# A change to a kernel

A Trainium2 kernel in raw Bass. Each change is traced through the code before it is run; then its result is given, and at the end why.

## The inputs

From the reference program:

~~~python
kernel_name = 'mk_seq_preln_d1_jaxref_r4_84cfb2'
~~~

The reference program's inputs, by name, type and shape:

~~~text
L0_attn_x: float32 [16, 512, 256]
L0_attn_qkv_w: float32 [256, 768]
L0_attn_qkv_b: float32 [768]
L0_attn_proj_w: float32 [256, 256]
L0_attn_proj_b: float32 [256]
L0_attn_norm1_g: float32 [256]
L0_attn_norm1_b: float32 [256]
L0_attn_norm2_g: float32 [256]
L0_attn_norm2_b: float32 [256]
L0_attn_fc1_w: float32 [256, 1024]
L0_attn_fc1_b: float32 [1024]
L0_attn_fc2_w: float32 [1024, 256]
L0_attn_fc2_b: float32 [256]
L0_ffn_alpha: float32 []
L0_ffn_w_gate: float32 [256, 8]
L0_ffn_b_gate: float32 [8]
L0_ffn_W1m: float32 [256, 1024]
L0_ffn_b1m: float32 [1024]
L0_ffn_W2m: float32 [1024, 256]
L0_ffn_b2m: float32 [256]
L0_ffn_W1e: float32 [8, 256, 1024]
L0_ffn_b1e: float32 [8, 1024]
L0_ffn_W2e: float32 [8, 1024, 256]
L0_ffn_b2e: float32 [8, 256]
~~~

## The kernel

This version passes the check below. Parts that the changes do not touch are left out, as marked.

~~~python
from contextlib import ExitStack
import concourse.bass as bass
from concourse import mybir
P = 128
EPS = 1e-5
N_POOL = 22
class Plan:
    def __init__(self):
        self.ops, self.count, self.per, self.stage, self.final = [], {}, {}, None, {}
    def op(self, engine, kind, index, make, waits=(), dma=False, apart=False):
        if kind is not None:
            self.per[kind] = self.per.get(kind, 0) + (16 if dma else 1)
            assert (kind, index) not in self.count, (kind, index)
            self.count[(kind, index)] = self.per[kind]
        self.ops.append((self.stage, engine, kind, make, list(waits), 16 if dma else 1, apart))
    def emit(self, name, engine, sems, row_of, last=False):
        for stage, eng, kind, make, waits, amount, apart in self.ops:
            if eng != name or stage not in row_of:
                continue
            row = row_of[stage]
            least = {}
            for w in waits:
# ... lines 23 to 36 left out
    def __init__(self, runs):
        self.runs = runs
def before(kind, index):
    return ((kind, index), Back(1))
def beside(kind, index):
    return ((kind, index), Back(-1))
def build(nc, x, qkv_w, qkv_b, proj_w, proj_b, g1, b1, g2, b2, fc1_w, fc1_b, fc2_w, fc2_b,
          alpha, w_gate, b_gate, W1m, b1m, W2m, b2m, W1e, b1e, W2e, b2e, out):
    f32, f32r, u32 = mybir.dt.float32, mybir.dt.float32r, mybir.dt.uint32
    ALU, ACT, AX = mybir.AluOpType, mybir.ActivationFunctionType, mybir.AxisListType
    ROWS, T, D = x.shape
    HID = fc1_w.shape[1]
    E = w_gate.shape[1]
    KD, KH, NT = D // P, HID // P, T // P
    HD, RAD = 16, 7
    HS = 4
    QB = P // HS
    NB = T // QB
    KW = 48
    G = 2
    UB = NB // 2
    NP_ = UB // 2
    LEFT = 8
    ZW = LEFT + T + 26
    NCH = 3 * KH
    NX = 2 * KH
    RING = 4
    with ExitStack() as ctx:
        def sb(name, shape, dt=f32):
            return ctx.enter_context(nc.sbuf_tensor(name, shape, dt))
        def pair(name, shape):
            return [sb(f"{name}_hi", shape, f32r), sb(f"{name}_lo", shape, f32r)]
# ... lines 69 to 73 left out
        wm2 = pair("wm2", [P, KH, D])
        CW = KD * P + D
        raw = sb("raw", [P, RING, CW])
        wx = pair("wx", [P, RING, CW])
        xin = sb("xin", [P, NT, D])
        y = sb("y", [P, NT, D])
        sx = sb("sx", [P, NT, D])
        acc = sb("acc", [P, NT, D])
        tm = sb("tm", [P, NT, D])
        zT = pair("zT", [P, KD, ZW])
        z3 = pair("z3", [P, KD, T])
        zf = sb("zf", [P, T])
        kT = sb("kT", [P, ZW])
        qm = sb("qm", [P, 2, UB, HS * QB])
        kb = sb("kb", [P, 2, UB, G * KW])
        vb = sb("vb", [P, NB // 2, KD * G, P])
        pr = sb("pr", [P, 2, 2, G, 4, 64])
        pT = sb("pT", [P, G, NP_, P])
        smax = sb("smax", [P, 2, UB * G])
        rinv = sb("rinv", [P, 4, 2, G, 4])
        hf = sb("hf", [P, 3, T])
        hr = pair("hr", [P, 2, T])
        ident = sb("ident", [P, P])
        band = sb("band", [P, KW])
        hmask = sb("hmask", [P, HS])
        one = sb("one", [1, 1])
        ones = one[:, :].to_broadcast([1, P])
        keep = sb("keep", [P, 3])
        bv = sb("bv", [P, D])
        bproj = sb("bproj", [P, D])
        bfc2 = sb("bfc2", [P, D])
        b2all = sb("b2all", [E + 1, D])
        NSM = E * KH + 2 * KH + 2 * KD + 4 * KD
        small = pT[0:NSM, 0, 0, :]
        smallT = sb("smallT", [P, NSM])
        wg = sb("wg", [P, KD, E])
        bg = sb("bg", [1, E])
        iota = sb("iota", [1, E])
        mhalf = sb("mhalf", [P, 2 * NT])
        st = sb("st", [P, NT, 6])
        mv = sb("mv", [P, 3, NT, 2])
        ve = sb("ve", [P, 2 * NT])
        rs = sb("rs", [P, 4 * NT])
        msum = sb("msum", [P, KD])
        lg = sb("lg", [1, E])
        m8 = sb("m8", [1, 8])
        idx = sb("idx", [1, 8], u32)
        idf = sb("idf", [1, 2])
        tw = sb("tw", [1, 4])
        al = sb("al", [1, 2])
        NR = 3 * E + 3
        rrow = sb("rrow", [1, NR])
        bc = sb("bc", [P, NR])
        cb = sb("cb", [E + 1, 1])
        b1x = sb("b1x", [P, 2, KH])
        b1t = sb("b1t", [P, KH, E])
        psB = ctx.enter_context(nc.psum_tensor("psB", [P, 4, 512], f32))
        psA = ctx.enter_context(nc.psum_tensor("psA", [P, 4, 512], f32))
# ... lines 132 to 138 left out
        def three(eng, dst, a, b, start, stop):
            for n, (u, v) in enumerate(((0, 0), (0, 1), (1, 0))):
                last = eng.matmul(dst, a[u], b[v], start=start and n == 0, stop=stop and n == 2)
            return last
        freed = {b: None for b in range(4)}
        def use(bank, readers):
            freed[bank] = readers
        def bankwait(bank):
            return [(("bank", bank), Back(1))] if freed[bank] is None else list(freed[bank])
        def ffn_weights(n):
            s, e, m = n % RING, n // KH, n % KH
            def load1(sp, row, s=s, e=e, m=m):
                ex = regs[e]
                return sp.dma_start(raw[:, s, 0:KD * P].rearrange("p (k n) -> p k n", k=KD),
                                    W1e[bass.ds(ex, 1), :, m * P:(m + 1) * P].rearrange("a (k p) n -> p (a k) n", p=P))
            def load2(sp, row, s=s, e=e, m=m):
                ex = regs[e]
                return sp.dma_start(raw[:, s, KD * P:], W2e[bass.ds(ex, 1), m * P:(m + 1) * P, :].rearrange("a p n -> p (a n)"))
            free = [("w_hi", n - RING), ("w_lo", n - RING)] if n >= RING else [before("w_hi", NX - RING + n), before("w_lo", NX - RING + n)]
            op("sp", f"raw{s}", (n, 0), load1, free, dma=True)
            op("sp", f"raw{s}", (n, 1), load2, dma=True)
        def ffn_split(n):
            s = n % RING
            free = ("down", KH + n - RING) if n >= RING else before("down", NCH - RING + n)
            op("pool", "w_hi", n, lambda g, r, s=s: g.tensor_scalar(wx[0][:, s, :], raw[:, s, :], 1.0, 0.0, ALU.mult, ALU.add),
               [(f"raw{s}", (n, 1)), free], apart=True)
            op("pool", "w_lo", n, lambda g, r, s=s: g.tensor_tensor(wx[1][:, s, :], raw[:, s, :], wx[0][:, s, :].bitcast(f32), ALU.subtract),
               [("w_hi", n)])
        def chunk_weights(m):
            if m < KH:
                return ([[w[:, k, m * P:(m + 1) * P] for w in wm1] for k in range(KD)], [w[:, m, :] for w in wm2])
            s = (m - KH) % RING
            return ([[w[:, s, k * P:(k + 1) * P] for w in wx] for k in range(KD)], [w[:, s, KD * P:] for w in wx])
        def h_split(kinds, m, pos, fpos, up_key, src, func, bias, h_free, t_free):
            op("act", kinds[0], m, lambda a, r: a.activation(hf[:, fpos, :], src, func, bias=bias), [up_key] + t_free)
            op("act", kinds[1], m, lambda a, r: a.activation(hr[0][:, pos, :], hf[:, fpos, :], ACT.Copy),
               [(kinds[0], m)] + h_free)
            op("dve", kinds[2], m, lambda v, r: v.tensor_tensor(hr[1][:, pos, :], hf[:, fpos, :], hr[0][:, pos, :].bitcast(f32), ALU.subtract),
               [(kinds[1], m)])
        def ffn_up(m):
            w1, _ = chunk_weights(m)
            waits = [("z3_lo", 1)] if m == 0 else []
            if m >= KH:
                waits += [("w_lo", m - KH)]
            waits += [("gelu", m - 2)] if m >= 2 else [before("gelu", NCH - 2 + m)]
            def mm(pe, r, m=m):
                for k in range(KD):
                    last = three(pe, psB[:, m % 2, :], w1[k], [z[:, k, :] for z in z3], k == 0, k == KD - 1)
                return last
            op("pe", "up", m, mm, waits)
        SPLIT = 19
        TR3 = 31
        order = [("f", m) for m in range(SPLIT)] + [("m", m) for m in range(KH)] + [("f", m) for m in range(SPLIT, NCH)]
        def ring_free(q, depth, ffn_kind, mlp_kind):
            me, m = order[q]
            prev, n = order[q - depth]
            if me == "m":
                return [(mlp_kind, n)] if prev == "m" else [before(ffn_kind, n)]
            own = [(ffn_kind, m - depth)] if m >= depth else []
            if q < depth:
                return [before(ffn_kind, NCH - depth + q)]
            return [beside(mlp_kind, n)] + own if prev == "m" else [(ffn_kind, n)]
        def hidden_free(q):
            return ring_free(q, 2, "down", "mdown"), ring_free(q, 3, "h_lo", "mh_lo")
        def ffn_hidden(m, q):
            if m < KH:
                bias = smallT[:, oM + m:oM + m + 1]
            else:
                bias = b1x[:, (m - KH) // KH, m % KH:m % KH + 1]
            h_free, t_free = hidden_free(q)
            h_split(("gelu", "h_hi", "h_lo"), m, q % 2, q % 3, ("up", m), psB[:, m % 2, :], ACT.Gelu_apprx_tanh, bias,
                    h_free, t_free + ([("b1x", 1)] if m == KH else []))
        def ffn_down(m, q):
            _, w2 = chunk_weights(m)
            f, j = divmod(m, KH)
            waits = [("h_lo", m)]
            if j == 0:
                waits += [("acc", (f - 1, 1))] if f else [before("acc", (2, 1))]
            def mm(pe, r, j=j, m=m):
                for i in range(NT):
                    a = [h[:, q % 2, i * P:(i + 1) * P] for h in hr]
                    last = three(pe, psB[:, 2 + i // 2, (i % 2) * D:(i % 2 + 1) * D], a, w2,
                                 j == 0 and i % 2 == 0, j == KH - 1 and i % 2 == 1)
                return last
            op("pe", "down", m, mm, waits)
            if j == KH - 1:
                for h in range(2):
                    waits = [("down", m)] + ([("acc", (f - 1, h))] if f else [("acc0", 0)])
                    c = bc[:, 3 * E + f:3 * E + f + 1]
                    sl = acc[:, 2 * h:2 * h + 2, :].rearrange("p i n -> p (i n)")
                    op("dve", "acc", (f, h), lambda v, r, h=h, c=c, sl=sl: v.scalar_tensor_tensor(
                        sl, psB[:, 2 + h, :], c, sl, ALU.mult, ALU.add), waits)
        regs = {}
        def route_load():
            def load(sp, row):
                for e in range(2):
                    regs[e] = sp.value_load(idx[0:1, e:e + 1], min_val=0, max_val=E - 1)
            op("sp", None, None, lambda sp, row: load(sp, row), [("idx", 0)], apart=True)
        def route_bcast():
            b = 0
            def mm(pe, r):
                pe.matmul(psA[:, b, 0:NR], ones, rrow[:, :], start=True, stop=True)
                return pe.matmul(psA[0:E + 1, b, 256:257], rrow[:, 2 * E:3 * E + 1], one[:, :], start=True, stop=True)
            op("pe", "route1", 0, mm, [("rrow", 6), ("bank", b)])
            op("dve", "cb", 0, lambda v, r: v.tensor_copy(cb[:, :], psA[0:E + 1, b, 256:257]),
               [("route1", 0), before("route2", 0)])
            op("dve", "bc", 0, lambda v, r: v.tensor_copy(bc[:, :], psA[:, b, 0:NR]), [before("acc", (2, 1)), before("b1x", 1)])
            use(b, [before("bc", 0)])
            for k in range(2):
                op("dve", "b1t", k, lambda v, r, k=k: v.tensor_tensor(
                    b1t[:, :, :], smallT[:, oE:oE + E * KH].rearrange("p (e c) -> p c e", e=E),
                    bc[:, k * E:(k + 1) * E].unsqueeze(1).to_broadcast([P, KH, E]), ALU.mult),
                   [("bc", 0)] + ([("b1x", 0)] if k else []))
                op("dve", "b1x", k, lambda v, r, k=k: v.tensor_reduce(b1x[:, k, :], b1t[:, :, :], AX.X, ALU.add),
                   [("b1t", k), before("gelu", NCH - 1)])
        def route_bias():
            b = 3
            op("pe", "route2", 0, lambda pe, r: pe.matmul(psA[:, b, 0:D], cb[:, :].to_broadcast([E + 1, P]), b2all[:, :], start=True, stop=True),
               [("cb", 0), ("bank", b)])
            op("dve", "acc0", 0, lambda v, r: v.tensor_tensor(
                acc[:, :, :], sx[:, :, :], psA[:, b, 0:D].unsqueeze(1).to_broadcast([P, NT, D]), ALU.add),
               [("route2", 0), before("store", 0), ("x2", 1)])
            use(b, [before("acc0", 0)])
        def norm_before(kind, i, n):
            return before(kind, (2, i) if i is not None else 2) if n == 1 else \
                (kind, (1 - n // 2, i) if i is not None else 1 - n // 2)
        def stats(n, src, ready):
            for i in range(NT):
                op("dve", "st", (n, i), lambda v, r, i=i: v.bn_stats(st[:, i, :], src[:, i, :]),
                   (ready[i] if i < len(ready) else []) + [norm_before("mv", i, n)])
            for i in range(NT):
                op("dve", "mv", (n, i), lambda v, r, i=i, n=n: v.bn_aggr(mv[:, n, i, :], st[:, i, :]),
                   [("st", (n, i))] + ([before("rstd", n)] if i == 0 else []), apart=True)
        def power(n, adds, free):
            w = len(adds) * NT
            at = (0, 2 * NT, 3 * NT)[n]
            for j, (a_, b_) in enumerate(adds):
                op("pool", "vare", (n, j), lambda g, r, j=j, a_=a_, b_=b_: g.tensor_scalar(
                    ve[:, j * NT:(j + 1) * NT], mv[:, n, :, 1], a_, b_, ALU.mult, ALU.add),
                   [("mv", (n, NT - 1)), norm_before("rstd", None, n)], apart=True)
            op("pool", "rstd", n, lambda g, r: g.tensor_tensor(rs[:, at:at + w], ve[:, 0:w], mhalf[:, 0:w], ALU.pow),
               [("vare", (n, len(adds) - 1))] + free)
            return rs[:, at:at + w]
        def norm1_stats():
            stats(0, xin, [[("xload", 0)]])
        def norm1_power():
            power(0, [(1.0, EPS), (1.0 + EPS, EPS * EPS)], [("y", NT - 1)])
        def norm1_z():
            for i in range(NT):
                op("dve", "z", (0, i), lambda v, r, i=i: v.tensor_scalar(
                    tm[:, i, :], xin[:, i, :], mv[:, 0, i, 0:1], rs[:, NT + i:NT + i + 1], ALU.subtract, ALU.mult),
                   [("rstd", 0), ("tr3", 1)] if i == 0 else [])
        def first_norm1():
# ... lines 292 to 294 left out
            for j, (a_, b_) in enumerate(((1.0, EPS), (1.0 + EPS, EPS * EPS))):
                op("pool", "vare0", j, lambda g, r, j=j, a_=a_, b_=b_: g.tensor_scalar(
                    ve[:, j * NT:(j + 1) * NT], mv[:, 0, :, 1], a_, b_, ALU.mult, ALU.add), [("mv0", NT - 1)], apart=True)
            op("pool", "rstd0", 0, lambda g, r: g.tensor_tensor(rs[:, 0:2 * NT], ve[:, :], mhalf[:, :], ALU.pow), [("vare0", 1)])
            for i in range(NT):
                op("dve", "z0", i, lambda v, r, i=i: v.tensor_scalar(
                    tm[:, i, :], xin[:, i, :], mv[:, 0, i, 0:1], rs[:, NT + i:NT + i + 1], ALU.subtract, ALU.mult),
                   [("rstd0", 0)] if i == 0 else [])
            op("pe", None, None, lambda pe, r: None, [("z0", NT - 1)])
        def norm1_y():
            for i in range(NT):
                op("dve", "y", i, lambda v, r, i=i: v.tensor_scalar(
                    y[:, i, :], xin[:, i, :], mv[:, 0, i, 0:1], rs[:, i:i + 1], ALU.subtract, ALU.mult),
                   [before("sx", 0), before("rstd", 0)] if i == 0 else [])
            op("pool", "yb", 0, lambda g, r: g.tensor_tensor(
                y[:, :, :], y[:, :, :], bproj[:, :].unsqueeze(1).to_broadcast([P, NT, D]), ALU.add), [("y", NT - 1)])
        def transposes(kind, c, bank, waits):
            def mm(pe, r):
                for i in range(NT):
                    last = pe.transpose(psA[:, bank, i * P:(i + 1) * P], tm[:, i, c * P:(c + 1) * P], ident[:, :])
                return last
            op("pe", kind, c, mm, waits + bankwait(bank))
        def split_T(kind, c, bank, src_key, gain, bias, dst, off, free, banks_reader):
            op("act", kind + "_f", c, lambda a, r: a.activation(zf[:, :], psA[:, bank, :], ACT.Identity, bias=bias, scale=gain),
               [src_key, banks_reader])
            use(bank, [(kind + "_f", c)])
            op("act", kind + "_hi", c, lambda a, r: a.activation(dst[0][:, c, off:off + T], zf[:, :], ACT.Copy),
               [(kind + "_f", c)] + free)
            op("dve", kind + "_lo", c, lambda v, r: v.tensor_tensor(
                dst[1][:, c, off:off + T], zf[:, :], dst[0][:, c, off:off + T].bitcast(f32), ALU.subtract),
               [(kind + "_hi", c)])
        def split_plain(kind, c, bank, src_key, dst, off, free, accum=None):
            op("act", kind + "_hi", c, lambda a, r: a.activation(dst[0][:, c, off:off + T], psA[:, bank, :], ACT.Identity, accum_out=accum)
               if accum is not None else a.activation(dst[0][:, c, off:off + T], psA[:, bank, :], ACT.Identity),
               [src_key] + free)
            op("dve", kind + "_lo", c, lambda v, r: v.tensor_tensor(
                dst[1][:, c, off:off + T], psA[:, bank, :], dst[0][:, c, off:off + T].bitcast(f32), ALU.subtract),
               [(kind + "_hi", c)])
            use(bank, [(kind + "_lo", c)])
        def tr1(c):
            transposes("tr1", c, 2 + c, [before("z", (0, NT - 1))])
            zf_free = ("t1_lo", 0) if c else before("t2_lo", 1)
            split_T("t1", c, 2 + c, ("tr1", c), smallT[:, oG1 + c:oG1 + c + 1], smallT[:, oB1 + c:oB1 + c + 1],
                    zT, LEFT, [before("mup", KH - 1)], zf_free)
        def project_qk(c, which, bank):
            col = which * D + c * P
            def mm(pe, r):
                for k in range(KD):
                    last = three(pe, psA[:, bank, :], [w[:, k, col:col + P] for w in wqkv],
                                 [z[:, k, LEFT:LEFT + T] for z in zT], k == 0, k == KD - 1)
                return last
            op("pe", "qk", (c, which), mm, [("t1_lo", 1)] + bankwait(bank))
        def keys(c):
            project_qk(c, 1, 0)
            j = KD + c
            op("act", "kT", c, lambda a, r: a.activation(
                kT[:, LEFT:LEFT + T], psA[:, 0, :], ACT.Identity, bias=smallT[:, oQK + j:oQK + j + 1]),
               [("qk", (c, 1)), ("kb", (1, 1)) if c else before("kb", (3, 1))])
            use(0, [("kT", c)])
            for th in range(2):
                u = 2 * c + th
                for g in range(G):
                    rows = slice(64 * g, 64 * g + 64)
                    first = kT[rows, LEFT - RAD + th * UB * QB:LEFT - RAD + th * UB * QB + 1]
                    win = bass.AP(first.tensor, first.offset, [first.ap[0], [QB, UB], [1, KW]])
                    op("act", "kb", (u, g), lambda a, r, th=th, g=g, rows=rows, win=win: a.activation(
                        kb[rows, th, :, g * KW:(g + 1) * KW], win, ACT.Copy),
                       [("kT", c), ("score", (u - 2, 1)) if c else before("score", (u + 2, 1))])
        def queries(c):
            project_qk(c, 0, 1)
        def query_blocks(u):
            c, th = divmod(u, 2)
            for s in range(HS):
                op("dve", "qm", (u, s), lambda v, r, s=s: v.tensor_scalar(
                    qm[:, th, :, s * QB:(s + 1) * QB],
                    psA[:, 1, th * UB * QB:(th + 1) * UB * QB].rearrange("p (b q) -> p b q", q=QB),
                    smallT[:, oQK + c:oQK + c + 1], hmask[:, s:s + 1], ALU.add, ALU.mult),
                   [("qk", (c, 0)), ("score", (u - 2, 1)) if c else before("score", (u + 2, 1))])
            use(1, [("qm", (u, HS - 1))])
        def values(n):
            bank = 2 + n % 2
            def mm(pe, r):
                for j in range(2):
                    base = LEFT - RAD + (4 * n + j) * QB
                    for k in range(KD):
                        last = three(pe, psA[:, bank, j * D:(j + 1) * D], [z[:, k, base:base + P] for z in zT],
                                     [w[:, k, 2 * D:] for w in wqkv], k == 0, k == KD - 1)
                return last
            op("pe", "val", n, mm, [("t1_lo", 1)] + bankwait(bank))
            for j in range(2):
                i = 2 * n + j
                kc = 0 if i == 0 else 2 if i == NB // 2 - 1 else 1
                for s in range(2):
                    rows = slice(64 * s, 64 * s + 64)
                    op("dve", "vb", (i, s), lambda v, r, i=i, j=j, s=s, rows=rows, kc=kc: v.scalar_tensor_tensor(
                        vb[rows, i, :, 64 * s:64 * s + 64], bv[rows, :].rearrange("p (g n) -> p g n", n=64),
                        keep[rows, kc:kc + 1], psA[rows, bank, j * D:(j + 1) * D].rearrange("p (g n) -> p g n", n=64),
                        ALU.mult, ALU.add),
                       [("val", n), before("av", (3, 1))])
            use(bank, [("vb", (2 * n + 1, 1))])
        def place(j):
            return 2 * (j % 2) + j // 2
        def score(u, b0):
            th = u % 2
            for h in range(2):
                bank = b0 + h
                def mm(pe, r, h=h, bank=bank):
                    for j in range(4):
                        b = 4 * h + j
                        dst = psA[:, bank, 0:4 * G * KW].rearrange("p (g b k) -> p g b k", g=G, k=KW)[:, :, place(j), :]
                        last = pe.matmul(dst, qm[:, th, b, :], kb[:, th, b, :].rearrange("p (g k) -> p g k", g=G),
                                         start=True, stop=True)
                    return last
                op("pe", "score", (u, h), mm, [("qm", (u, HS - 1)), ("kb", (u, 1))] + bankwait(bank))
                op("dve", "masked", (u, h), lambda v, r, h=h, bank=bank: v.scalar_tensor_tensor(
                    pr[:, th, h, :, :, 0:KW].rearrange("p g b k -> p (g b) k"),
                    psA[:, bank, 0:4 * G * KW].rearrange("p (n k) -> p n k", k=KW), HD ** -0.5,
                    band[:, :].unsqueeze(1).to_broadcast([P, 4 * G, KW]), ALU.mult, ALU.add),
                   [("score", (u, h)), ("trp", (u - 2, 1)) if u >= 2 else before("trp", (u + 2, 1))])
                use(bank, [("masked", (u, h))])
        def unit_scores(u):
            return pr[:, u % 2, :, :, :, 0:KW].rearrange("p t g b k -> p (t g b) k")
        def shift(u):
            th, s = u % 2, unit_scores(u)
            op("dve", "smax", u, lambda v, r: v.tensor_reduce(smax[:, th, :], s, AX.X, ALU.max), [("masked", (u, 1))])
            op("dve", "shift", u, lambda v, r: v.tensor_tensor(
                s, s, smax[:, th, :].unsqueeze(2).to_broadcast([P, UB * G, KW]), ALU.subtract), [("smax", u)])
        def exp(u):
            s = unit_scores(u)
            op("act", "exp", u, lambda a, r: a.activation(s, s, ACT.Exp), [("shift", u)])
        def sums(u):
            th, s = u % 2, unit_scores(u)
            op("dve", "ssum", u, lambda v, r: v.tensor_reduce(smax[:, th, :], s, AX.X, ALU.add), [("exp", u)])
            op("dve", "rinv", u, lambda v, r: v.reciprocal(
                rinv[:, u, :, :, :].rearrange("p t g b -> p (t g b)"), smax[:, th, :]), [("ssum", u)])
        def probT(u, b0):
            th = u % 2
            for g in range(G):
                bank = b0 + g
                def mm(pe, r, g=g, bank=bank):
                    for j in range(NP_):
                        last = pe.transpose(psA[:, bank, j * P:(j + 1) * P], pr[:, th, j // 2, g, 2 * (j % 2):2 * (j % 2) + 2, :].rearrange("p b k -> p (b k)"), ident[:, :])
                    return last
                op("pe", "trp", (u, g), mm, [("exp", u)] + bankwait(bank))
                op("act", "pT", (u, g), lambda a, r, g=g, bank=bank: a.activation(
                    pT[:, g, :, :].rearrange("p j q -> p (j q)"), psA[:, bank, :], ACT.Copy),
                   [("trp", (u, g)), ("av", (u - 1, g)) if u else before("av", (3, g))])
                use(bank, [("pT", (u, g))])
        def attend(u, b0):
            c, th = divmod(u, 2)
            for g in range(G):
                bank = b0 + g
                def mm(pe, r, g=g, bank=bank):
                    for j in range(NP_):
                        last = pe.matmul(psA[:, bank, j * P:(j + 1) * P], pT[:, g, j, :],
                                         vb[:, th * NP_ + j, c * G + g, :], start=True, stop=True)
                    return last
                op("pe", "av", (u, g), mm, [("pT", (u, g)), ("vb", (NB // 2 - 1, 1))] + bankwait(bank))
            for h in range(HS):
                for b in range(P // QB):
                    src = psA[QB * h:QB * h + QB, b0:b0 + 2, :].rearrange(
                        "p g (t j s n) -> p g t j s n", t=2, j=2, s=2)[:, :, :, b % 2, b // 2, HD * h:HD * h + HD]
                    f0 = c * P + HD * h
                    dst = tm[QB * b:QB * b + QB, 2 * th:2 * th + 2, c * P:(c + 1) * P].rearrange(
                        "p t (g n) -> p g t n", g=G)[:, :, :, HD * h:HD * h + HD]
                    w = rinv[QB * h:QB * h + QB, u, :, :, :].rearrange("p t g b -> p g t b")[:, :, :, place(b)]\
                        .unsqueeze(3).to_broadcast([QB, G, 2, HD])
                    op("dve", "att", (u, h, b), lambda v, r, src=src, dst=dst, w=w: v.tensor_tensor(dst, src, w, ALU.mult),
                       [("av", (u, 1)), ("rinv", u), ("tr1", 1)] if (h, b) == (0, 0) else [])
            for g in range(G):
                use(b0 + g, [("att", (u, HS - 1, P // QB - 1))])
        def attT(c, bank):
            transposes("trA", c, bank, [("att", (3, HS - 1, P // QB - 1))])
            split_plain("tA", c, bank, ("trA", c), zT, LEFT, [("val", NB // 4 - 1), ("qk", (1, 0))])
        def project(b0):
            for h in range(2):
                bank = b0 + h
                def mm(pe, r, h=h, bank=bank):
                    for j in range(2):
                        i = 2 * h + j
                        for k in range(KD):
                            last = three(pe, psA[:, bank, j * D:(j + 1) * D],
                                         [z[:, k, LEFT + i * P:LEFT + (i + 1) * P] for z in zT],
                                         [w[:, k, :] for w in wproj], k == 0, k == KD - 1)
                    return last
                op("pe", "proj", h, mm, [("tA_lo", 1)] + bankwait(bank))
                sl = y[:, 2 * h:2 * h + 2, :].rearrange("p i n -> p (i n)")
                op("dve", "x1", h, lambda v, r, bank=bank, sl=sl: v.tensor_tensor(sl, sl, psA[:, bank, :], ALU.add),
                   [("proj", h), ("yb", 0)])
                use(bank, [("x1", h)])
        def norm2_stats():
            stats(1, y, [[("x1", 0)], [], [("x1", 1)], []])
            power(1, [(1.0, EPS)], [before("z", (1, NT - 1))])
        def shortcut():
            op("pool", "sx", 0, lambda g, r: g.tensor_tensor(sx[:, :, :], xin[:, :, :], y[:, :, :], ALU.add),
               [("x1", 1), before("acc0", 0)])
            op("pool", "sxb", 0, lambda g, r: g.tensor_tensor(
                sx[:, :, :], sx[:, :, :], bfc2[:, :].unsqueeze(1).to_broadcast([P, NT, D]), ALU.add), [("sx", 0)])
        def norm2_apply():
            for i in range(NT):
                op("dve", "z", (1, i), lambda v, r, i=i: v.tensor_scalar(
                    tm[:, i, :], y[:, i, :], mv[:, 1, i, 0:1], rs[:, 2 * NT + i:2 * NT + i + 1], ALU.subtract, ALU.mult),
                   [("rstd", 1), ("trA", 1)] if i == 0 else [])
        def tr2(c, bank):
            transposes("tr2", c, bank, [("z", (1, NT - 1))])
            split_T("t2", c, bank, ("tr2", c), smallT[:, oG2 + c:oG2 + c + 1], smallT[:, oB2 + c:oB2 + c + 1],
                    zT, LEFT, [("proj", 1)], ("t2_lo", 0) if c else ("t1_lo", 1))
        def mlp_up(m):
            def mm(pe, r):
                for k in range(KD):
                    last = three(pe, psA[:, m % 2, :], [w[:, k, m * P:(m + 1) * P] for w in wf1],
                                 [z[:, k, LEFT:LEFT + T] for z in zT], k == 0, k == KD - 1)
                return last
            op("pe", "mup", m, mm, [("t2_lo", 1)] + bankwait(m % 2))
            use(m % 2, [("mgelu", m)])
        def mlp_hidden(m, q):
            h_free, t_free = hidden_free(q)
            h_split(("mgelu", "mh_hi", "mh_lo"), m, q % 2, q % 3, ("mup", m), psA[:, m % 2, :], ACT.Gelu,
                    smallT[:, oF + m:oF + m + 1], h_free, t_free)
        def mlp_down(m, q):
            def mm(pe, r):
                for i in range(NT):
                    a = [h[:, q % 2, i * P:(i + 1) * P] for h in hr]
                    last = three(pe, psA[:, 2 + i // 2, (i % 2) * D:(i % 2 + 1) * D], a, [w[:, m, :] for w in wf2],
                                 m == 0 and i % 2 == 0, m == KH - 1 and i % 2 == 1)
                return last
            op("pe", "mdown", m, mm, [("mh_lo", m)] + (bankwait(2) + bankwait(3) if m == 0 else []))
            if m == KH - 1:
                for h in range(2):
                    sl = sx[:, 2 * h:2 * h + 2, :].rearrange("p i n -> p (i n)")
                    op("dve", "x2", h, lambda v, r, h=h, sl=sl: v.tensor_tensor(sl, sl, psA[:, 2 + h, :], ALU.add),
                       [("mdown", KH - 1), ("sxb", 0)])
                    use(2 + h, [("x2", h)])
        def xload():
            op("sp", "xload", 0, lambda sp, r: sp.dma_start(
                xin[:, :, :], x[bass.ds((r + 1) % ROWS, 1), :, :].rearrange("a (i p) n -> p (a i) n", p=P)),
               [("sx", 0), ("y", NT - 1)], dma=True)
        def norm3_stats():
            stats(2, sx, [[("x2", 0)], [], [("x2", 1)], []])
            power(2, [(1.0, EPS)], [before("z", (2, NT - 1))])
        def norm3_apply():
            for i in range(NT):
                op("dve", "z", (2, i), lambda v, r, i=i: v.tensor_scalar(
                    tm[:, i, :], sx[:, i, :], mv[:, 2, i, 0:1], rs[:, 3 * NT + i:3 * NT + i + 1], ALU.subtract, ALU.mult),
                   [("rstd", 2), ("tr2", 1)] if i == 0 else [])
        def tr3(c, bank):
            transposes("tr3", c, bank, [("z", (2, NT - 1))])
            split_plain("z3", c, bank, ("tr3", c), z3, 0, [before("up", NCH - 1), before("router", 0)], msum[:, c:c + 1])
        def router(bank):
            def mm(pe, r):
                for k in range(KD):
                    last = pe.matmul(psA[0:1, bank, 0:E], msum[:, k:k + 1], wg[:, k, :], start=k == 0, stop=k == KD - 1)
                return last
            op("pe", "router", 0, mm, [("z3_hi", 1)] + bankwait(bank))
            use(bank, [("lg", 0)])
            op("dve", "lg", 0, lambda v, r: v.scalar_tensor_tensor(
                lg[:, :], psA[0:1, bank, 0:E], 1.0 / T, bg[:, :], ALU.mult, ALU.add), [("router", 0)])
            op("dve", "m8", 0, lambda v, r: v.max(m8[:, :], lg[:, :]), [("lg", 0)], apart=True)
            op("dve", "idx", 0, lambda v, r: v.max_index(idx[:, :], m8[:, :], lg[:, :]), [("m8", 0), before(f"raw{RING - 1}", (NX - 1, 1))], apart=True)
        def route_row():
            op("dve", "tw", 0, lambda v, r: v.tensor_tensor(tw[:, 0:1], m8[:, 0:1], m8[:, 1:2], ALU.subtract), [("m8", 0)])
            op("act", "tanh", 0, lambda a, r: a.activation(tw[:, 1:2], tw[:, 0:1], ACT.Tanh, scale=0.5), [("tw", 0)])
            op("dve", "idf", 0, lambda v, r: v.tensor_copy(idf[:, :], idx[:, 0:2]), [("idx", 0)])
            for k in range(2):
# ... lines 559 to 578 left out
        def first_layer(w, dst):
            v = w.rearrange("(k p) n -> p k n", p=P)
            for k in range(KD):
                for h in range(HID // CW):
                    c = slice(h * CW, (h + 1) * CW)
                    pieces.append((v[:, k, c], [d[:, k, c] for d in dst], None))
        def second_layer(w, dst):
            v = w.rearrange("(m p) n -> p m n", p=P)
            n = CW // D
            for m in range(0, KH, n):
                pieces.append((v[:, m:m + n, :], [d[:, m:m + n, :] for d in dst], n))
# ... lines 590 to 592 left out
        second_layer(W2m, wm2)
        def raw_piece(n):
            _, dst, inner = pieces[n]
            width = 1
            for d in dst[0].shape[1:]:
                width *= d
            v = raw[:, n % RING, 0:width]
            return v.rearrange("p (k n) -> p k n", k=inner) if inner else v
        start_steps = []
        def weights(a, b):
            def f():
                for n in range(a, b):
                    s = n % RING
                    _, dst, _ = pieces[n]
                    op("sp", f"praw{s}", n, lambda sp, r, n=n: sp.dma_start(raw_piece(n), pieces[n][0]),
                       [("p_lo", n - RING)] if n >= RING else [], dma=True)
                    op("act", "p_hi", n, lambda a, r, n=n, dst=dst: a.activation(dst[0], raw_piece(n), ACT.Copy), [(f"praw{s}", n)])
                    op("dve", "p_lo", n, lambda v, r, n=n, dst=dst: v.tensor_tensor(
                        dst[1], raw_piece(n), dst[0].bitcast(f32), ALU.subtract), [("p_hi", n)])
            start_steps.append(f)
            return f
        def ready(n):
            def f():
                op("pe", None, None, lambda pe, r: None, [("p_lo", n - 1)])
            start_steps.append(f)
            return f
        def both(f, *args):
            return lambda: [f(*a) for a in args]
        steps = {
            -1: [route_load, weights(0, 4), both(tr1, (0,), (1,))],
            0: [route_row],
            1: [route_bcast, ready(4), both(keys, (0,)), weights(4, 6)],
            2: [both(queries, (0,)), both(query_blocks, (0,), (1,))],
            3: [norm1_y, route_bias, both(values, (0,)), weights(6, 8)],
            4: [both(score, (0, 0)), both(shift, (0,)), both(values, (1,))],
            5: [both(score, (1, 0)), both(shift, (1,)), weights(8, 10)],
            6: [both(exp, (0,), (1,)), both(keys, (1,)), both(queries, (1,)), both(query_blocks, (2,)), both(sums, (0,))],
            7: [both(query_blocks, (3,)), both(values, (2,)), both(probT, (0, 0))],
            8: [both(values, (3,)), both(sums, (1,)), weights(10, 12)],
            9: [both(attend, (0, 2)), both(probT, (1, 0)), both(score, (2, 0))],
            10: [both(shift, (2,)), both(attend, (1, 2)), both(score, (3, 0)), both(shift, (3,)), both(exp, (2,), (3,)), weights(12, 13)],
            11: [both(sums, (2,)), both(probT, (2, 0)), both(sums, (3,))],
            12: [both(attend, (2, 2)), both(probT, (3, 0))],
            13: [both(attend, (3, 2))],
            14: [both(attT, (0, 0), (1, 1)), ready(5)],
            15: [both(project, (2,)), norm2_stats],
            16: [norm2_apply],
            17: [both(tr2, (0, 0), (1, 1)), ready(13)],
            SPLIT: [shortcut],
            SPLIT + 3: [xload, weights(13, 17)],
            SPLIT + 5: [weights(17, 21)],
            SPLIT + 6: [norm1_stats, norm1_power],
            SPLIT + 9: [norm3_stats],
            SPLIT + 10: [norm3_apply],
            TR3: [both(tr3, (0, 0), (1, 1)), norm1_z],
            TR3 + 1: [both(router, (0,))],
        }
        route_steps = (route_load, route_row, route_bcast, route_bias)
        def run_steps(s):
            for f in steps.get(s, ()):
                p.stage = "route" if f in route_steps else "start" if f in start_steps else "attn"
                f()
        p.stage = "start"
        first_norm1()
        run_steps(-1)
        loads = 0
        for q in range(len(order) + 2):
            if q < len(order):
                kind, m = order[q]
                if kind == "f":
                    p.stage = "ffn"
                    while loads < NX and loads < m + RING + 1:
                        ffn_weights(loads)
                        loads += 1
                    if 3 <= m < 3 + RING:
                        ffn_split(m - 3)
                    ffn_up(m)
                else:
                    p.stage = "attn"
# ... lines 672 to 690 left out
        sems = {k: ctx.enter_context(nc.semaphore(f"s_{k}")) for k in p.per}
        start = {k: ctx.enter_context(nc.semaphore(f"c_{k}")) for k in
                 ("x", "small", "rows", "pool", "dve", "smallT", "smallP")}
        p.idle = ctx.enter_context(nc.semaphore("c_idle"))
        def prime(engine, name):
            for k in p.per:
                if any(o[1] == name and o[2] == k for o in p.ops):
                    engine.sem_inc(sems[k], p.per[k])
        def runs(engine, name):
            p.emit(name, engine, sems, {"start": 0, "attn": 0})
            with engine.Fori(0, ROWS - 1) as i:
                p.emit(name, engine, sems, {"route": i, "ffn": i, "attn": i + 1})
            p.emit(name, engine, sems, {"route": ROWS - 1, "ffn": ROWS - 1}, last=True)
        block = ctx.enter_context(nc.Block())
        @block.sync
        def _(sp):
            prime(sp, "sp")
            sp.dma_start(xin[:, :, :], x[0, :, :].rearrange("(i p) n -> p i n", p=P)).then_inc(start["x"], 16)
            rows = [(b1e.rearrange("e (c p) -> (e c) p", p=P), oE, E * KH), (b1m.rearrange("(c p) -> c p", p=P), oM, KH),
                    (fc1_b.rearrange("(c p) -> c p", p=P), oF, KH), (qkv_b.rearrange("(c p) -> c p", p=P)[0:2 * KD, :], oQK, 2 * KD),
                    (g1.rearrange("(c p) -> c p", p=P), oG1, KD), (b1.rearrange("(c p) -> c p", p=P), oB1, KD),
                    (g2.rearrange("(c p) -> c p", p=P), oG2, KD), (b2.rearrange("(c p) -> c p", p=P), oB2, KD)]
            for src, at, n in rows:
                sp.dma_start(small[at:at + n, :], src).then_inc(start["small"], 16)
            row = lambda a: a.rearrange("(o n) -> o n", o=1)
            for src, dst in ((qkv_b[2 * D:3 * D], bv), (proj_b, bproj), (fc2_b, bfc2)):
                sp.dma_start(dst[:, :], row(src).to_broadcast([P, D])).then_inc(start["rows"], 16)
            sp.dma_start(b2all[0:E, :], b2e).then_inc(start["rows"], 16)
            sp.dma_start(b2all[E:E + 1, :], row(b2m)).then_inc(start["rows"], 16)
            sp.dma_start(wg[:, :, :], w_gate.rearrange("(k p) e -> p k e", p=P)).then_inc(start["rows"], 16)
            sp.dma_start(bg[:, :], row(b_gate)).then_inc(start["rows"], 16)
            sp.dma_start(al[:, 0:1], row(alpha)).then_inc(start["rows"], 16)
            sp.wait_ge(start["smallT"], 1)
            runs(sp, "sp")
            sp.wait_ge(sems["store"], (ROWS + 1) * p.per["store"])
        @block.gpsimd
        def _(g):
            prime(g, "pool")
            n = 0
            def link(ins):
                nonlocal n
                n += 1
                ins.then_inc(start["pool"], 1)
                g.wait_ge(start["pool"], n)
            link(g.memset(ident[:, :], 0.0))
            link(g.affine_select(out=ident[:, :], in_=ident[:, :], compare_op=ALU.not_equal, fill=1.0, base=0,
                                 pattern=[[-1, P]], channel_multiplier=1))
            link(g.memset(mhalf[:, :], -0.5))
            link(g.memset(band[:, :], 0.0))
            for h in range(HS):
                v = band[QB * h:QB * h + QB, :]
                link(g.affine_select(out=v, in_=v, compare_op=ALU.is_ge, fill=-1e30, base=0, pattern=[[1, KW]], channel_multiplier=-1))
                link(g.affine_select(out=v, in_=v, compare_op=ALU.is_ge, fill=-1e30, base=2 * RAD, pattern=[[-1, KW]], channel_multiplier=1))
            link(g.memset(hmask[:, :], 1.0))
            for h in range(2):
                v = hmask[64 * h:64 * h + 64, :]
                link(g.affine_select(out=v, in_=v, compare_op=ALU.is_ge, fill=0.0, base=0, pattern=[[-HD, HS]], channel_multiplier=1))
                link(g.affine_select(out=v, in_=v, compare_op=ALU.is_ge, fill=0.0, base=HD - 1, pattern=[[HD, HS]], channel_multiplier=-1))
            link(g.memset(keep[:, :], 1.0))
            link(g.affine_select(out=keep[:, 0:1], in_=keep[:, 0:1], compare_op=ALU.is_ge, fill=0.0, base=-RAD, pattern=[[0, 1]], channel_multiplier=1))
            link(g.affine_select(out=keep[:, 2:3], in_=keep[:, 2:3], compare_op=ALU.is_ge, fill=0.0, base=64 + QB + RAD - 1, pattern=[[0, 1]], channel_multiplier=-1))
            link(g.memset(one[:, :], 1.0))
            link(g.iota(iota[:, :], pattern=[[1, E]], base=0, channel_multiplier=0, allow_small_or_imprecise_dtypes=True))
            g.wait_ge(start["rows"], 16 * 8)
            runs(g, "pool")
            assert n == N_POOL, n
        @block.vector
        def _(v):
            prime(v, "dve")
            zeros = [kT[:, 0:LEFT], kT[:, LEFT + T:ZW], kb[:, :, :, :], pr[:, :, :, :, :, :], vb[:, :, :, :]]
            for z in zT:
                zeros += [z[:, :, 0:LEFT].bitcast(f32), z[:, :, LEFT + T:ZW].bitcast(f32)]
            for z in zeros:
                v.memset(z, 0.0).then_inc(start["dve"], 1)
            v.wait_ge(start["rows"], 16 * 8)
            v.tensor_scalar(rrow[:, 3 * E:3 * E + 1], al[:, 0:1], 0.1, 1.0, ALU.max, ALU.min).then_inc(start["dve"], 1)
            v.wait_ge(start["dve"], len(zeros) + 1)
            v.tensor_scalar(al[:, 1:2], rrow[:, 3 * E:3 * E + 1], -1.0, 1.0, ALU.mult, ALU.add).then_inc(start["dve"], 1)
            v.wait_ge(start["dve"], len(zeros) + 2)
            v.wait_ge(start["smallP"], 1)
            v.tensor_copy(smallT[:, :], psA[:, 0, 0:NSM]).then_inc(start["smallT"], 1)
            v.wait_ge(start["smallT"], 1)
            v.wait_ge(start["x"], 16)
            v.wait_ge(start["pool"], N_POOL)
            runs(v, "dve")
        @block.scalar
        def _(a):
            prime(a, "act")
            a.wait_ge(start["smallT"], 1)
            a.wait_ge(start["dve"], len(zT) * 2 + 5)
            runs(a, "act")
        @block.tensor
        def _(pe):
            prime(pe, "pe")
            pe.wait_ge(start["small"], 16 * 8)
            pe.wait_ge(start["pool"], N_POOL)
            pe.transpose(psA[:, 0, 0:NSM], small[:, :], ident[0:NSM, 0:NSM]).then_inc(start["smallP"], 1)
            pe.wait_ge(start["smallT"], 1)
            pe.wait_ge(start["rows"], 16 * 8)
            runs(pe, "pe")
_INS = ['L0_attn_x', 'L0_attn_qkv_w', 'L0_attn_qkv_b', 'L0_attn_proj_w', 'L0_attn_proj_b', 'L0_attn_norm1_g',
        'L0_attn_norm1_b', 'L0_attn_norm2_g', 'L0_attn_norm2_b', 'L0_attn_fc1_w', 'L0_attn_fc1_b', 'L0_attn_fc2_w',
        'L0_attn_fc2_b', 'L0_ffn_alpha', 'L0_ffn_w_gate', 'L0_ffn_b_gate', 'L0_ffn_W1m', 'L0_ffn_b1m', 'L0_ffn_W2m',
        'L0_ffn_b2m', 'L0_ffn_W1e', 'L0_ffn_b1e', 'L0_ffn_W2e', 'L0_ffn_b2e']
def kernel(**inputs):
    import numpy as np
    import concourse.bacc as bacc
    from concourse.bass_utils import run_bass_kernel_spmd
    nc = bacc.Bacc("TRN2", target_bir_lowering=False, num_devices=1)
    arrays, args = {}, []
    for name in _INS:
        a = np.ascontiguousarray(inputs[name])
        if a.ndim == 0:
            a = a.reshape(1)
        arrays["in_" + name] = a
        args.append(nc.dram_tensor("in_" + name, a.shape, mybir.dt.from_np(a.dtype), kind="ExternalInput").ap())
    shape = arrays["in_L0_attn_x"].shape
    args.append(nc.dram_tensor("out_x", shape, mybir.dt.float32, kind="ExternalOutput").ap())
# ... lines 809 to 812 left out
~~~

## The check

Each version is built for the chip and then run in the instruction-level simulator with its race detector on. The run must end, and the outputs must be finite and agree with the reference within bounds. A version can fail by a data race, a semaphore race, a deadlock, NaN or inf, wrong values, a read of memory that it has not written, or a refusal by the build. The simulator fills memory that was never written with NaN and refuses most reads of bytes that still belong to an earlier tile. The race detector takes semaphore waits and drains, with what follows from them, as order. Queue order serves between TensorE's matmuls and transposes, except in the row-tile case below; on another engine it does not order a compute instruction's write after an earlier compute instruction's read, whatever the distance. It also counts as data races, when nothing orders them, two engines on one PSUM bank and 32-partition quadrant, reads included; two matmuls from different row tiles of one tiling mode into one bank and quadrant; and two Pool instructions in which different Q7 cores both read or both write the same 16 partitions, the cores being counted from each operand's start partition. A wait on an engine's compute instruction covers its earlier compute instructions. Most reads of SBUF or PSUM bytes last written under another tensor's name are refused, padding included.

## Change 1, to the kernel above

~~~diff
--- before.py
+++ after.py
@@ -97,6 +97,7 @@
         band = sb("band", [P, KW])
         hmask = sb("hmask", [P, HS])
         one = sb("one", [1, 1])
+        nil = sb("nil", [1, 1])
         ones = one[:, :].to_broadcast([1, P])
         keep = sb("keep", [P, 3])
         bv = sb("bv", [P, D])
@@ -186,8 +187,8 @@
                     last = three(pe, psB[:, m % 2, :], w1[k], [z[:, k, :] for z in z3], k == 0, k == KD - 1)
                 return last
             op("pe", "up", m, mm, waits)
-        SPLIT = 19
-        TR3 = 31
+        SPLIT = 20
+        TR3 = 32
         order = [("f", m) for m in range(SPLIT)] + [("m", m) for m in range(KH)] + [("f", m) for m in range(SPLIT, NCH)]
         def ring_free(q, depth, ffn_kind, mlp_kind):
             me, m = order[q]
@@ -616,15 +617,19 @@
                 op("pe", None, None, lambda pe, r: None, [("p_lo", n - 1)])
             start_steps.append(f)
             return f
+        def table(n, func):
+            return lambda: op("act", "table", n, lambda a, r: a.activation(nil[:, :], one[:, :], func),
+                              [("table", n - 1) if n else before("table", 2)])
         def both(f, *args):
             return lambda: [f(*a) for a in args]
+        GELU_TANH = ACT.Gelu_apprx_tanh
         steps = {
-            -1: [route_load, weights(0, 4), both(tr1, (0,), (1,))],
-            0: [route_row],
-            1: [route_bcast, ready(4), both(keys, (0,)), weights(4, 6)],
-            2: [both(queries, (0,)), both(query_blocks, (0,), (1,))],
-            3: [norm1_y, route_bias, both(values, (0,)), weights(6, 8)],
-            4: [both(score, (0, 0)), both(shift, (0,)), both(values, (1,))],
+            -1: [table(0, GELU_TANH), route_load, weights(0, 4), both(tr1, (0,))],
+            0: [both(tr1, (1,)), route_row],
+            1: [ready(4), both(keys, (0,)), weights(4, 6)],
+            2: [route_bcast, both(queries, (0,)), both(query_blocks, (0,))],
+            3: [both(query_blocks, (1,)), both(values, (0,)), weights(6, 8)],
+            4: [norm1_y, route_bias, both(score, (0, 0)), both(shift, (0,)), both(values, (1,))],
             5: [both(score, (1, 0)), both(shift, (1,)), weights(8, 10)],
             6: [both(exp, (0,), (1,)), both(keys, (1,)), both(queries, (1,)), both(query_blocks, (2,)), both(sums, (0,))],
             7: [both(query_blocks, (3,)), both(values, (2,)), both(probT, (0, 0))],
@@ -636,12 +641,13 @@
             13: [both(attend, (3, 2))],
             14: [both(attT, (0, 0), (1, 1)), ready(5)],
             15: [both(project, (2,)), norm2_stats],
-            16: [norm2_apply],
+            16: [norm2_apply, table(1, ACT.Gelu)],
             17: [both(tr2, (0, 0), (1, 1)), ready(13)],
             SPLIT: [shortcut],
             SPLIT + 3: [xload, weights(13, 17)],
             SPLIT + 5: [weights(17, 21)],
             SPLIT + 6: [norm1_stats, norm1_power],
+            SPLIT + 7: [table(2, GELU_TANH)],
             SPLIT + 9: [norm3_stats],
             SPLIT + 10: [norm3_apply],
             TR3: [both(tr3, (0, 0), (1, 1)), norm1_z],
@@ -777,6 +783,7 @@
         def _(a):
             prime(a, "act")
             a.wait_ge(start["smallT"], 1)
+            a.wait_ge(start["pool"], N_POOL)
             a.wait_ge(start["dve"], len(zT) * 2 + 5)
             runs(a, "act")
         @block.tensor
~~~

### Trace

1. The diff, hunk by hunk:
   - `nil`, a new [1,1] SBUF tensor.
   - `SPLIT` 19→20 and `TR3` 31→32, which shift `order`, the hr/hf ring slots and every SPLIT- or TR3-relative step.
   - `table(n, func)`, a ScalarE op reading `one` and writing `nil`, with new semaphore "table" and three increments per row.
   - Steps -1 to 4: `tr1(1)` moves to step 0 (bank 3). `route_bcast` moves from step 1 to the head of step 2 (psA bank 0), so it now follows `keys(0)` (bank 0). `query_blocks(1)` moves to 3; `norm1_y` and `route_bias` (bank 3) move to 4.
   - `table(1)` at step 16 and `table(2)` at SPLIT+7.
   - ScalarE waits for `start["pool"] >= N_POOL`.
   - emit, first_norm1, kernel, project and route_row are partly left out, as is the part of the main loop that places hidden, down and steps.

2. Is `nil`/`one` initialised and legal? `one` is written by `link(g.memset(one[:, :], 1.0))`, and the new `a.wait_ge(start["pool"], N_POOL)` covers it. `nil` is only written. Both are fp32 SBUF [1,1] at partition 0, legal for ScalarE. Growth is tiny.

3. Can "table" hang or race? Row r: table 0 waits for the previous row's table 2, 1 waits for 0, 2 waits for 1. Only ScalarE increments, and `prime` gives 3 for row -1. Counts run 3, then 4, 5, 6. Each wait points to an earlier op of the same queue. The successive writes of `nil` are ordered by these waits. Closed.

4. Do SPLIT=20 and TR3=32 fit? The old TR3+1=32 and `range(len(order)+2)` suggest KH=8, NCH=24 and len(order)=32, so q runs 0 to 33. Step TR3+1=33 still runs, at the last trip. MLP chunks take q=20..27 and f chunks 20..23 take q=28..31. For q=28, `ring_free` gives `beside(mlp_kind, 6)` plus ("down", 18). For q=20 (MLP 0) it gives `before("down", 18)`; for q=0, `before("down", 22)`, the chunk at q=30, same parity. The hf ring at q=0 names chunk 21 at q=29: slot 29%3=2, while q=0 is slot 0. The slot-0 user is q=30, chunk 22. Is that a fault?

5. For step 4's hf question: at depth 3, q=0, the wait is `before("h_lo", NCH-3)` = chunk 21, but hf slot 0 was last used in the previous row at q=30 (chunk 22) and q=27. len(order)=32 is not a multiple of 3, so this exists independently of SPLIT. The old order also put chunks 21..23 at q=29..31. The last reader of chunk 22 is the DVE h_lo(22). up(23) and down(22) lie in between: gelu(0) waits up(0), and TensorE had by then waited for h_lo(23) in down(23) at the previous row's tail. A wait on up(0) covers TensorE's earlier work, so the read is ordered. Closed by `waits = [("h_lo", m)]`.

6. Bank 3: `tr1(1)` at step 0 writes it and t1_f(1) reads it. route2 at step 4 waits ("bank",3) and cb. TensorE passed `[("t1_lo", 1)]` in qk(0,1) at step 1, and t1_lo(1) follows t1_hi(1) and t1_f(1). `values(1)`, later in step 4, waits `before("acc0", 0)` through `use`. Closed. Bank 2 is held by `use(2, [("t1_f", 0)])`, which values(0) waits on.

7. `norm1_y` at step 4: y is consumed by x1 at step 15 through yb, and xload waits for y. `b1x` is read first at chunk 8, behind ("b1x",1); acc0 is consumed by acc(0,h), which waits for it. The later places have their waits.

8. Bank 0 in the loop body, in the new order. Step 1: `keys(0)` calls `project_qk(0, 1, 0)`, writing psA bank 0 for all 128 partitions and 512 columns. ScalarE kT(0) reads `psA[:, 0, :]` after qk(0,1), and `use(0, [("kT", 0)])` records that reader. Step 2: `route_bcast` does not call `bankwait(0)`. Its waits are the fixed `[("rrow", 6), ("bank", b)]`.

9. What does ("bank",0) name? `bankwait` uses the same key with Back(1) for a first user in a row, so it stands for the bank's last reader in the schedule, here `lg` after the router (`use(bank, [("lg", 0)])`). In a route op of row i it is row i's lg, queued before this trip. emit is partly left out, but nothing printed makes that fixed key mean kT(0). rrow(6) derives from the routing values of row i, not from kT of row i+1.

10. Does another TensorE wait before route1 cover kT(0)? Between qk(0,1) at q=1 and route1 at q=2 there is up(2), which waits gelu(0), and perhaps down(0), which waits h_lo(0). These cover kT(0) only if gelu(0) or h_hi(0) is queued on ScalarE after it. `table(2)` at SPLIT+7, the last MLP trip, hints that the hidden part of a chunk is issued in its own trip; then gelu(0) precedes kT(0) and covers nothing. The placement lines are left out, so this is likely rather than certain. `queries(0)` comes after route1, and score, which waits for kb and hence kT, comes only at step 4.

11. Result in that order: the route1 matmuls write bank 0, columns 0:NR and column 256, while kT(0) may be reading the same bank and quadrants. The Trainium skill's PSUM page makes TensorE-write against ScalarE-read on one bank × quadrant a collision unless a semaphore keeps them apart. TensorE queue order orders the two writes only, not ScalarE's read. Formerly route1 came first and keys(0) waited `before("bc", 0)`, which guarded both directions; the swap leaves kT(0) without a guard from route1.

12. Ranking: the bank 0 write-after-read is met at the first loop trip, and a race detector reports it whatever the timing. The table ops, the bank 3 move and the shifted rings close. The remaining doubt is where the left-out lines queue gelu(0). The forecast is a data race on psA bank 0 between route1 and kT(0).

Verdict before the run: it fails with a data race (chance of passing: 15 in 100).

### Result

The version failed with a data race.

~~~text
PsumBankConflict: PSUM bank conflict (core 0): Activation READ(psA) and the earlier PE WRITE(psA) both use PSUM bank 4, partitions 0-31, and nothing orders them: the earlier instruction is PE instruction #416 and engine Activation is only synchronized with PE instructions through #397.
Prior Instruction I-3771 :  PE Matmult wait:S[s_lg]>=R[PE_tmp_3729] out=[dt.float32@psA_set:[[2048, 128], [1, 27]]] in=[dt.float32@rrow_set:[[27, 1], [1, 27]], dt.float32@one_set:[[1, 1], [0, 128]]] start_tensor_calc=True stop_tensor_calc=True tile_size=(32, 128) tile_position=(0, 0) 
Current Instruction I-2626 : ACT Activation wait:S[s_kb]>=R[Activation_tmp_2580] out=[dt.float32@kT_set+8:[[546, 128], [1, 512]]] in=[dt.float32@psA_set:[[2048, 128], [1, 512]], dt.float32@smallT_set+82:[[92, 128], [1, 1]], 1, 0] func=ActivationFunctionType.Identity  update:S[s_kT]++1
~~~

## Trying a fix

Steps 8 to 11 found this: PE #416 (I-3771) is `route_bcast`'s write of psA bank 0, PSUM bank 4; I-2626 is `kT(0)`'s read, synchronized with PE only through #397. Route row i needs row i+1's `kT(0)`, which is `beside("kT", 0)`.

~~~diff
--- before.py
+++ after.py
@@ -241,5 +241,5 @@
                 pe.matmul(psA[:, b, 0:NR], ones, rrow[:, :], start=True, stop=True)
                 return pe.matmul(psA[0:E + 1, b, 256:257], rrow[:, 2 * E:3 * E + 1], one[:, :], start=True, stop=True)
-            op("pe", "route1", 0, mm, [("rrow", 6), ("bank", b)])
+            op("pe", "route1", 0, mm, [("rrow", 6), ("bank", b), beside("kT", 0)])
             op("dve", "cb", 0, lambda v, r: v.tensor_copy(cb[:, :], psA[0:E + 1, b, 256:257]),
                [("route1", 0), before("route2", 0)])
~~~

The wait orders both route1 matmuls after `kT(0)`, which depends only on earlier TensorE work, so no cycle arises. Later `kT(1)` follows route1 through qk(1,1). Bank 3 is already covered by qk's wait for `t1_lo(1)`. The risk is the left-out emit: the last row has no next attention row, so it must drop the wait, as `ring_free`'s use of `beside` makes likely. A hidden second fault is less likely. Chance of passing: 86 in 100.

The patched version passed the check.

The run confirms that the wait cures the fault and that the last row ends, which the forecast left to the unseen emit; it was not run on a chip. "depends only on earlier TensorE work" is false: kT(0) also waits `before("kb", (3, 1))`, the previous row's ScalarE op, which still closes no cycle. Change 1 stays whole; given up is any overlap of kT(0) with route1 and the TensorE work behind it.

## Why change 1 failed

The deciding rule is that a TensorE write and a ScalarE read of one PSUM bank and quadrant need a semaphore order; it comes from the Trainium skill's PSUM page and the check. Before the change route1 came first, and `use(b, [before("bc", 0)])` made `keys(0)` wait for its reader. On a chip an overlap raises `PSUM_COLLISION` and may give wrong reads; route1 could also overwrite columns that kT(0) has not read. Whether that happens depends on timing.

The trace in hindsight. The forecast was right, and steps 8 to 11 decided it. Step 6 meets the same kind of fixed key, ("bank",3) in route2, and holds: its argument through t1_lo(1) orders route2 after t1_f(1), an order for which route1 had no counterpart with kT(0). Step 10 rested in part on a guess about where gelu(0) is queued; the failing run shows that no wait, printed or left out, ordered route1 after kT(0), and the patched version supplies that wait. It passed with the rings of steps 4 and 5 as the change left them, so no fault was reported there. Step 1 is wrong that `project` is partly left out: it is printed whole.

To carry over. When a step that waits on a fixed bank key is moved behind another user of that PSUM bank, check that its wait names that user's last reader, or that other waits already order it after that reader, as t1_lo(1) does for bank 3; TensorE queue order does not cover a ScalarE read.
